# A change to a kernel

A Trainium2 kernel in raw Bass. Each change is traced through the code before it is run; then its result is given, and at the end why.

## The inputs

From the reference program:

~~~python
kernel_name = 'mk_macaron_d1_jaxref_r4_77d11f'
_drawn_inputs = setup_inputs
def setup_inputs(seed: int=0):
    np.random.seed(seed)
    _w = jnp.asarray
    def _L0_attn_setup():
        import jax, jax.numpy as jnp
        import numpy as np
        D_MODEL = 512
        N_HEAD = 16
        HEAD_DIM = D_MODEL // N_HEAD
        SCALE = 1.0 / HEAD_DIM ** 0.5
        key = jax.random.key(seed)
        kx, kq, kk, kv, ko = jax.random.split(key, 5)
        std = 1.0 / np.sqrt(D_MODEL)
        return {'x': jax.random.normal(kx, (2, 512, D_MODEL), dtype=jnp.float32), 'w_q': jax.random.normal(kq, (D_MODEL, D_MODEL), dtype=jnp.float32) * std, 'w_k': jax.random.normal(kk, (D_MODEL, D_MODEL), dtype=jnp.float32) * std, 'w_v': jax.random.normal(kv, (D_MODEL, D_MODEL), dtype=jnp.float32) * std, 'w_o': jax.random.normal(ko, (D_MODEL, D_MODEL), dtype=jnp.float32) * std}
    _L0_attn_in = _L0_attn_setup()
    def _L0_ffn_setup():
        import jax, jax.numpy as jnp
        import numpy as np
        @jax.custom_vjp
        def ste_sign(x):
            return jnp.sign(x)
        def _ste_fwd(x):
            return (jnp.sign(x), None)
        def _ste_bwd(_, g):
            return (g,)
        ste_sign.defvjp(_ste_fwd, _ste_bwd)
        D_MODEL = 512
        D_HIDDEN = 2048
        key = jax.random.key(seed)
        k_x, k_up, k_dn = jax.random.split(key, 3)
        x = jax.random.normal(k_x, (2, 512, D_MODEL), dtype=jnp.float32)
        up_weight = jax.random.normal(k_up, (D_HIDDEN, D_MODEL), dtype=jnp.float32) * 0.02
        down_weight = jax.random.normal(k_dn, (D_MODEL, D_HIDDEN), dtype=jnp.float32) * 0.02
        up_scale = jnp.ones((D_HIDDEN,), dtype=jnp.float32)
        down_scale = jnp.ones((D_MODEL,), dtype=jnp.float32)
        output_scale = jnp.ones((1,), dtype=jnp.float32)
        return {'x': x, 'up_weight': up_weight, 'down_weight': down_weight, 'up_scale': up_scale, 'down_scale': down_scale, 'output_scale': output_scale}
    _L0_ffn_in = _L0_ffn_setup()
    _d = {'L0_attn_x': _L0_attn_in['x'], 'L0_attn_w_q': _L0_attn_in['w_q'], 'L0_attn_w_k': _L0_attn_in['w_k'], 'L0_attn_w_v': _L0_attn_in['w_v'], 'L0_attn_w_o': _L0_attn_in['w_o'], 'L0_ffn_up_weight': _L0_ffn_in['up_weight'], 'L0_ffn_down_weight': _L0_ffn_in['down_weight'], 'L0_ffn_up_scale': _L0_ffn_in['up_scale'], 'L0_ffn_down_scale': _L0_ffn_in['down_scale'], 'L0_ffn_output_scale': _L0_ffn_in['output_scale']}
    _x0 = _d['L0_attn_x']
    _d['L0_attn_x'] = jax.random.normal(jax.random.fold_in(jax.random.key(seed), 1), (2, 2048, 512), dtype=_x0.dtype)
    del _x0
    return _d
def setup_inputs(seed=0):
    import zlib
    import numpy as np
    out = dict(_drawn_inputs(seed))
    spreads = {'L0_ffn_up_scale': (1.0, 0.2), 'L0_ffn_down_scale': (1.0, 0.2)}
    factors = {'L0_attn_w_q': 8.0, 'L0_attn_w_k': 8.0, 'L0_attn_w_v': 8.0, 'L0_attn_w_o': 8.0}
    for name, (base, spread) in spreads.items():
        noise = np.random.default_rng([zlib.crc32(name.encode()), seed]).standard_normal(out[name].shape)
        drawn = base * np.exp(spread * noise) if base else spread * noise
        out[name] = jnp.asarray(drawn.astype(out[name].dtype))
    for name, factor in factors.items():
        out[name] = (out[name] * factor).astype(out[name].dtype)
    return out
~~~

## The kernel

This version passes the check below. Parts that the changes do not touch are left out, as marked.

~~~python
import concourse.bass as bass
from concourse import mybir
from contextlib import ExitStack
F32 = mybir.dt.float32
F32R = mybir.dt.float32r
ALU = mybir.AluOpType
ACT = mybir.ActivationFunctionType
AX = mybir.AxisListType
P = 128
BATCH, SEQ, D, HID = 2, 2048, 512, 2048
TOK = BATCH * SEQ
HEADS, HD = 16, 32
SCALE = 1.0 / HD ** 0.5
EPS = 1e-5
CH = 512
NCH = TOK // CH
DT = D // P
HT = HID // P
KT = SEQ // P
QC = SEQ // CH
NH = BATCH * HEADS
PARTS3 = ((0, 0), (0, 1), (1, 0))
def f32(ap):
    return ap.bitcast(F32)
NV, NA = 16, 3
class Norm:
    def __init__(self, nc, ctx, tag, ones_mean):
        def sb(n, shape, dt=F32):
            return ctx.enter_context(nc.sbuf_tensor(f"{tag}_{n}", shape, dt))
        self.nc, self.ones = nc, ones_mean
# ... lines 31 to 37 stand in the diff
        self.work = sb("work", [P, DT, CH])
        self.mean_ps = ctx.enter_context(nc.psum_tensor(f"{tag}_mean", [P, CH], F32))
        self.var_ps = ctx.enter_context(nc.psum_tensor(f"{tag}_varps", [P, CH], F32))
        self.dve = ctx.enter_context(nc.semaphore(f"{tag}_norm_dve"))
        self.act = ctx.enter_context(nc.semaphore(f"{tag}_norm_act"))
        self.pe = ctx.enter_context(nc.semaphore(f"{tag}_norm_pe"))
    def vector(self, dve, k, m, x, lo, hi):
# ... lines 45 to 55 left out
        elif k == 4:
            dve.wait_ge(self.pe, m * 2 + 1)
            mean = self.mean_ps[:].unsqueeze(1).to_broadcast([P, DT, CH])
            ins = nc.vector.tensor_tensor(self.cent[:], x, mean, ALU.subtract)
        elif k == 5:
            dve.wait_ge(self.act, m * NA + 1)
            ins = nc.vector.tensor_tensor(self.pair[:], self.work[:, 0:2, :], self.work[:, 2:4, :], ALU.add)
# ... lines 63 to 71 stand in the diff
        elif k == 10:
            dve.wait_ge(self.act, m * NA + 2)
            ins = nc.vector.reciprocal(self.inv[:], self.std[:])
        elif k == 11:
            ins = nc.vector.scalar_tensor_tensor(self.tmp[:], self.var[:], -0.5, self.inv[:], ALU.mult, ALU.mult)
# ... lines 77 to 87 left out
    def scalar(self, act, k, m, hi):
        nc = self.nc
        act.wait_ge(self.dve, m * NV + (5, 10, 15)[k])
        if k == 0:
            ins = nc.scalar.activation(self.work[:], self.cent[:], ACT.Square)
        elif k == 1:
            ins = nc.scalar.activation(self.std[:], self.var[:], ACT.Sqrt)
        else:
            ins = nc.scalar.activation(hi, self.work[:], ACT.Copy)
        ins.then_inc(self.act, 1)
    def tensor(self, pe, k, m):
# ... lines 99 to 110 stand in the diff
        def ps(n):
# ... lines 112 to 186 stand in the diff
                        for ht in range(HT):
# ... lines 188 to 211 stand in the diff
                        for ht in range(HT):
                            act.wait_ge(up_ready, n * HT + ht + 1)
                            act.wait_ge(hid_ready, n * HT + ht + 1)
                            nc.scalar.activation(hid[:, ht % RAW, :], up_ps[ht % 2][:], ACT.Relu,
                                                 scale=vecs["up"][:, ht:ht + 1])
# ... lines 217 to 280 stand in the diff
        stored = [sem(f"stored{i}") for i in range(RING)]
        NT = 12
        PER = 80
        BEFORE = (16, 48, 80)
        with nc.Block() as block:
            @block.sync
# ... lines 287 to 298 stand in the diff
                        for t in range(NT):
                            sp.wait_ge(out_read, RING + n * NT + t + 1)
                            s = t % RING
                            if t < 8:
                                rows = slice((t % 4) * P, (t % 4 + 1) * P)
                                for part, src in ((0, o_hi), (1, o_lo)):
                                    dst = qk_parts[t // 4][part][rows, bass.ds(n * CH, CH)]
                                    sp.dma_start(dst, f32(src[:, s, :])).then_inc(stored[s], 16)
# ... lines 307 to 314 stand in the diff
                for s in range(RING):
                    sp.wait_ge(stored[s], PER * NCH + 16)
            DVE_AT = {0: (0, 1, 2, 3), 3: (4,), 5: (5, 6, 7, 8), 7: (9,), 8: (10,), 9: (11, 12, 13, 14), 11: (15,)}
            ACT_AT = {3: 0, 7: 1, 10: 2}
            PE_AT = {2: 0, 7: 1}
# ... lines 320 to 333 stand in the diff
                        for t in range(NT):
                            s = t % RING
                            if t < 8:
                                dve.wait_ge(act_read, n * 8 + t + 1)
                                nc.vector.tensor_tensor(o_lo[:, s, :], out_ps[s][:], f32(o_hi[:, s, :]),
                                                        ALU.subtract).then_inc(out_read, 1)
                            else:
                                dve.wait_ge(stored[s], n * PER + BEFORE[2])
                                dve.wait_ge(out_ready, n * NT + t + 1)
# ... lines 343 to 358 stand in the diff
                        for t in range(NT):
                            s = t % RING
                            if t < 8:
                                act.wait_ge(stored[s], n * PER + BEFORE[t // 4])
# ... lines 363 to 386 stand in the diff
                                        left, right = w[a][:, which, dt, i * P:(i + 1) * P], act_parts[b][:, dt, :]
                                    else:
                                        left, right = act_parts[b][:, dt, i * P:(i + 1) * P], w[a][:, which, dt, :]
                                    ins = nc.tensor.matmul(out_ps[t % RING][:], left, right,
                                                           start=(dt == 0 and (a, b) == (0, 0)),
# ... lines 392 to 402 stand in the diff
    PR = 8
    SR, MR = 3, 3
# ... lines 405 to 408 left out
    with ExitStack() as ctx:
        def sb(n, shape, dt=F32):
            return ctx.enter_context(nc.sbuf_tensor(f"att_{n}", shape, dt))
        def ps(n):
            return ctx.enter_context(nc.psum_tensor(f"att_{n}", [P, CH], F32))
        def sem(n):
            return ctx.enter_context(nc.semaphore(f"att_{n}"))
# ... lines 416 to 418 left out
        prob = [sb(f"p{i}", [P, SEQ]) for i in range(PR)]
# ... lines 420 to 430 left out
        loaded = [sem(f"loaded{i}") for i in range(NB)]
        ones_set = sem("ones_set")
        m_ready, m_read = sem("m_ready"), sem("m_read")
        neg_dve, neg_pe = sem("neg_dve"), sem("neg_pe")
        neg_loaded = sem("neg_loaded")
        s_ready, exp_done = sem("s_ready"), sem("exp_done")
        p_used = sem("p_used")
# ... lines 438 to 443 stand in the diff
        def freed(i):
            return i - 3 + 1 if i >= 3 else max(u for u in range(UNITS) if u % 3 == i % 3) - UNITS + 1
        with nc.Block() as block:
            def groups(eng, body):
                body(0, True, False)
# ... lines 449 to 452 left out
            def _(sp):
                def load(b, row, col):
                    for which, st in ((0, q_st[b]), (1, k_st[b])):
                        for i, part in enumerate(((0, 0, 1), (0, 1, 0))[which]):
                            sp.dma_start(f32(st[i * HD:(i + 1) * HD, :]),
                                         qk_parts[which][part][bass.ds(row, HD), bass.ds(col, SEQ)]).then_inc(loaded[b], 16)
                    sp.dma_start(v_st[b][:], v_scr[bass.ds(col, SEQ), bass.ds(row, HD)].rearrange("(t p) d -> p t d", p=P)
                                 ).then_inc(loaded[b], 16)
# ... lines 461 to 465 left out
                def normalise(H, row, col):
# ... lines 467 to 470 left out
                    sp.dma_start(tot_t[:], sums_scr.rearrange("a (b c) -> (a b) c", c=KT)).then_inc(tail, 16)
                    sp.wait_ge(div, 2 * H + 1)
                    sp.dma_start(inv_scr.rearrange("a (b c) -> (a b) c", c=KT), inv_t[:]).then_inc(tail, 16)
                    sp.wait_ge(tail, T * H + 48)
                    for c in range(QC):
                        sp.dma_start(inv_b[c * HD:(c + 1) * HD, :], inv_scr[c:c + 1, :].to_broadcast([HD, CH])).then_inc(tail, 16)
                    sp.wait_ge(div, 2 * H + 2)
                    for c in range(QC):
# ... lines 479 to 484 stand in the diff
                        H = NB * g + j
                        if not (last and j):
                            sp.wait_ge(s_ready, 64 * H)
                            sp.wait_ge(p_used, PR + KT * H)
                            X = H + 3
                            load((j + 3) % NB, X % HEADS * HD, X // HEADS * SEQ)
                        if not (first and j == 0):
                            Y = H - 1
                            normalise(Y, Y % HEADS * HD, Y // HEADS * SEQ)
                        if not (last and j == NB - 1):
                            max_rows((j + 1) % NB, H + 1)
# ... lines 496 to 498 left out
            @block.gpsimd
            def _(pool):
# ... lines 501 to 506 stand in the diff
                        for i, kt in enumerate(POOLED):
                            if i == 0:
                                continue
                            pool.wait_ge(exp_done, SR + 64 * H + 4 * kt + 4)
                            if i == 1:
                                if not (first and j < 2):
                                    pool.wait_ge(t_ready, H - 1)
                                a = prob[POOLED[0] % PR]
                            else:
                                pool.wait_ge(summed, NA_ * (H + 1) + i - 1)
                                a = acc[j % 2]
                            nc.gpsimd.tensor_tensor(acc[j % 2][:], a[:], prob[kt % PR][:], ALU.add).then_inc(summed, 1)
# ... lines 519 to 567 left out
                dve.wait_ge(tail, 176 * (NH - 1) + 112)
                nc.vector.tensor_tensor(fin[:], un[:], inv_b[:], ALU.mult).then_inc(div, 1)
# ... lines 570 to 575 stand in the diff
                        act.wait_ge(div, 2 * H)
                    nc.scalar.activation(un[:], o_ps[:], ACT.Copy).then_inc(evac, 1)
                def copy_sums(H):
# ... lines 579 to 581 left out
                    nc.scalar.activation(total[:], t_ps[:], ACT.Copy).then_inc(evac, 1)
# ... lines 583 to 604 left out
            def _(pe):
# ... lines 606 to 688 left out
                                maxima(b, T, qt, 3)
                groups(pe, body)
# ... lines 691 to 751 stand in the diff
                def pair(cp, last):
                    for j in range(2):
# ... lines 754 to 784 stand in the diff
        def sb(n, shape, dt=F32):
            return ctx.enter_context(nc.sbuf_tensor(n, shape, dt))
        def dram(n, shape, dt=F32):
            return nc.dram_tensor(n, shape, dt, kind="Internal").ap()
        x1, x2 = dram("x_after_ffn", [P, DT, TOK]), dram("x_after_attention", [P, DT, TOK])
        qk_parts = [[dram(f"{n}_{part}", [D, TOK]) for part in ("hi", "lo")] for n in ("q", "k")]
        v_scr = dram("v_rows", [TOK, D])
        att = dram("attention_out", [D, TOK])
        sums_scr, inv_scr = dram("prob_sums", [QC, CH]), dram("prob_inverse", [QC, CH])
        ones_mean = sb("ones_mean", [P, P], F32R)
        ones_sum = sb("ones_sum", [P, HD])
        ident = sb("ident", [P, P])
        up_s, down_s, out_s = sb("up_s", [P, HT]), sb("down_s", [P, DT]), sb("out_s", [P, 1])
        vecs = {"up": up_s, "down": down_s}
# ... lines 799 to 801 left out
        with nc.Block() as block:
# ... lines 803 to 808 left out
            def _(pool):
                nc.gpsimd.memset(f32(ones_mean[:]), 1.0 / D)
                nc.gpsimd.memset(ones_sum[:], 1.0)
                nc.gpsimd.memset(ident[:], 0.0).then_inc(const_set, 1)
# ... lines 813 to 816 left out
            def _(dve):
                dve.wait_ge(const_loaded, 48)
# ... lines 819 to 829 stand in the diff
    from concourse import bacc
    from concourse.bass_utils import run_bass_kernel_spmd
# ... lines 832 to 836 left out
        "xT": tiles(x.reshape(TOK, D).T),
        "w_qT": tiles(np.asarray(L0_attn_w_q).T),
        "w_kT": tiles(np.asarray(L0_attn_w_k).T),
        "w_vT": tiles(np.asarray(L0_attn_w_v).T),
        "w_oT": tiles(np.asarray(L0_attn_w_o).T),
        "upT": tiles(np.asarray(L0_ffn_up_weight).T),
        "downT": tiles(np.asarray(L0_ffn_down_weight).T),
# ... lines 844 to 849 left out
    out = nc.dram_tensor("outT", (P, DT, TOK), F32, kind="ExternalOutput").ap()
# ... lines 851 to 854 left out
~~~

## The check

Each version is built for the chip and then run in the instruction-level simulator with its race detector on. The run must end, and the outputs must be finite and agree with the reference within bounds. A version can fail by a data race, a semaphore race, a deadlock, NaN or inf, wrong values, a read of memory that it has not written, or a refusal by the build. The simulator fills memory that was never written with NaN and refuses most reads of bytes that still belong to an earlier tile. The race detector takes semaphore waits and drains, with what follows from them, as order. Queue order serves between TensorE's matmuls and transposes, except in the row-tile case below; on another engine it does not order a compute instruction's write after an earlier compute instruction's read, whatever the distance. It also counts as data races, when nothing orders them, two engines on one PSUM bank and 32-partition quadrant, reads included; two matmuls from different row tiles of one tiling mode into one bank and quadrant; and two Pool instructions in which different Q7 cores both read or both write the same 16 partitions, the cores being counted from each operand's start partition. A wait on an engine's compute instruction covers its earlier compute instructions. Most reads of SBUF or PSUM bytes last written under another tensor's name are refused, padding included.

## Change 1, to the kernel above

~~~diff
--- before.py
+++ after.py
@@ -31,7 +31,6 @@
         self.pair = sb("pair", [P, 2, CH])
         self.sum = sb("sum", [P, CH])
         self.sum_hi, self.sum_lo = sb("sum_hi", [P, CH], F32R), sb("sum_lo", [P, CH], F32R)
-        self.sq_hi, self.sq_lo = sb("sq_hi", [P, CH], F32R), sb("sq_lo", [P, CH], F32R)
         self.var, self.std = sb("var", [P, CH]), sb("std", [P, CH])
         self.inv, self.tmp = sb("inv", [P, CH]), sb("tmp", [P, CH])
         self.cent = sb("cent", [P, DT, CH])
@@ -63,9 +62,9 @@
         elif k == 6:
             ins = nc.vector.tensor_tensor(self.sum[:], self.pair[:, 0, :], self.pair[:, 1, :], ALU.add)
         elif k == 7:
-            ins = nc.vector.tensor_copy(self.sq_hi[:], self.sum[:])
+            ins = nc.vector.tensor_copy(self.sum_hi[:], self.sum[:])
         elif k == 8:
-            ins = nc.vector.tensor_tensor(self.sq_lo[:], self.sum[:], f32(self.sq_hi[:]), ALU.subtract)
+            ins = nc.vector.tensor_tensor(self.sum_lo[:], self.sum[:], f32(self.sum_hi[:]), ALU.subtract)
         elif k == 9:
             dve.wait_ge(self.pe, m * 2 + 2)
             ins = nc.vector.tensor_scalar(self.var[:], self.var_ps[:], EPS, None, ALU.add)
@@ -99,12 +98,46 @@
         nc = self.nc
         pe.wait_ge(self.dve, m * NV + (4, 9)[k])
         out = (self.mean_ps, self.var_ps)[k]
-        hi, lo = ((self.sum_hi, self.sum_lo), (self.sq_hi, self.sq_lo))[k]
-        nc.tensor.matmul(out[:], self.ones[:], hi[:], start=True, stop=False)
-        nc.tensor.matmul(out[:], self.ones[:], lo[:], start=False, stop=True).then_inc(self.pe, 1)
+        nc.tensor.matmul(out[:], self.ones[:], self.sum_hi[:], start=True, stop=False)
+        nc.tensor.matmul(out[:], self.ones[:], self.sum_lo[:], start=False, stop=True).then_inc(self.pe, 1)
+class Stream:
+    def __init__(self, nc, ctx, tag, ones_mean):
+        def sb(n, dt=F32):
+            return ctx.enter_context(nc.sbuf_tensor(f"{tag}_{n}", [P, DT, CH], dt))
+        self.x = [sb(f"x{i}") for i in range(2)]
+        self.out = sb("out")
+        self.hi = [sb(f"hi{i}", F32R) for i in range(2)]
+        self.lo = [sb(f"lo{i}", F32R) for i in range(2)]
+        self.norm = Norm(nc, ctx, tag, ones_mean)
+        self.loaded = [ctx.enter_context(nc.semaphore(f"{tag}_loaded{i}")) for i in range(2)]
+        self.stored = ctx.enter_context(nc.semaphore(f"{tag}_stored"))
+    def load(self, sp, j, src, n):
+        sp.dma_start(self.x[j][:], chunk(src, n)).then_inc(self.loaded[j], 16)
+    def vector_norm(self, dve, k, m, j):
+        self.norm.vector(dve, k, m, self.x[j][:], self.lo[j][:], self.hi[j][:])
+    def scalar_norm(self, act, k, m, j):
+        self.norm.scalar(act, k, m, self.hi[j][:])
+class Signs:
+    def __init__(self, nc, ctx, tag, up_raw, down_raw, stages):
+        self.nc, self.up_raw, self.down_raw, self.stages = nc, up_raw, down_raw, stages
+        self.up = ctx.enter_context(nc.sbuf_tensor(f"{tag}_up_w", [P, DT, HID], F32R))
+        self.down = ctx.enter_context(nc.sbuf_tensor(f"{tag}_down_w", [P, HT, D], F32R))
+        self.loaded = [ctx.enter_context(nc.semaphore(f"{tag}_sign_loaded{i}")) for i in range(2)]
+        self.made = ctx.enter_context(nc.semaphore(f"{tag}_sign_made"))
+    def stage(self, q):
+        return self.stages[q % 2][:].rearrange("p a b -> p (a b)")
+    def load(self, sp, q):
+        if q >= 2:
+            sp.wait_ge(self.made, q - 1)
+        src = self.up_raw[:, q, :] if q < 4 else self.down_raw[:, 4 * (q - 4):4 * (q - 3), :].rearrange("p a b -> p (a b)")
+        sp.dma_start(self.stage(q), src).then_inc(self.loaded[q % 2], 16)
+    def make(self, act, q):
+        act.wait_ge(self.loaded[q % 2], 16 * (q // 2 + 1))
+        dst = self.up[:, q, :] if q < 4 else self.down[:, 4 * (q - 4):4 * (q - 3), :].rearrange("p a b -> p (a b)")
+        self.nc.scalar.activation(dst, self.stage(q), ACT.Sign).then_inc(self.made, 1)
 def chunk(ap, n):
     return ap[:, :, bass.ds(n * CH, CH)]
-def ffn_phase(nc, tag, x_in, x_out, up_raw, down_raw, vecs, ones_mean):
+def ffn_phase(nc, tag, st, signs, first_norm, x_in, x_out, next_in, m0, l0, vecs, qkv_stage=None):
     with ExitStack() as ctx:
         def sb(n, shape, dt=F32):
             return ctx.enter_context(nc.sbuf_tensor(f"{tag}_{n}", shape, dt))
@@ -112,75 +145,65 @@
             return ctx.enter_context(nc.psum_tensor(f"{tag}_{n}", [P, CH], F32))
         def sem(n):
             return ctx.enter_context(nc.semaphore(f"{tag}_{n}"))
-        up_w = sb("up_w", [P, DT, HID], F32R)
-        down_w = sb("down_w", [P, HT, D], F32R)
-        x = [sb(f"x{i}", [P, DT, CH]) for i in range(2)]
-        xh = [sb(f"xh{i}", [P, DT, CH], F32R) for i in range(2)]
-        xl = [sb(f"xl{i}", [P, DT, CH], F32R) for i in range(2)]
         RING, RAW = 4, 2
         hid_hi, hid_lo = sb("hid_hi", [P, RING, CH], F32R), sb("hid_lo", [P, RING, CH], F32R)
         hid = sb("hid", [P, RAW, CH])
-        norm = Norm(nc, ctx, tag, ones_mean)
+        norm, x, parts = st.norm, st.x, (st.hi, st.lo)
         up_ps = [ps(f"up{i}") for i in range(2)]
         down_ps = [ps(f"down{i}") for i in range(DT)]
-        x_loaded = [sem(f"x_loaded{i}") for i in range(2)]
-        x_stored = [sem(f"x_stored{i}") for i in range(2)]
-        w_loaded = [sem(f"w_loaded{i}") for i in range(4)]
-        w_neg, w_sign = sem("w_neg"), sem("w_sign")
         up_ready = sem("up_ready")
         up_read = sem("up_read")
         hid_ready = sem("hid_ready")
         hid_used = sem("hid_used")
         down_read = sem("down_read")
+        out_stored = sem("out_stored")
         LAG = 3
+        DVE_AT = {1: (0, 1), 2: (2, 3), 4: (4,), 6: (5, 6), 7: (7, 8), 9: (9,), 11: (10,),
+                  12: (11, 12, 13), 13: (14,), 15: (15,)}
+        ACT_AT = {4: 0, 9: 1, 13: 2}
+        PE_AT = {3: 0, 8: 1}
+        NP = NCH // 2
         with nc.Block() as block:
-            NP = NCH // 2
-            def xstage(q):
-                return (norm.cent if q % 2 == 0 else norm.work)[:].rearrange("p a b -> p (a b)")
+            def pairs(eng, body):
+                with eng.Fori(0, NP - 1) as cp:
+                    body(cp, False)
+                body(NP - 1, True)
+            def ahead(last, j):
+                return next_in is not None or not (last and j)
             @block.sync
             def _(sp):
-                for q in range(4):
-                    if q >= 2:
-                        sp.wait_ge(w_sign, 2 * (q - 1))
-                    sp.dma_start(xstage(q), up_raw[:, q, :]).then_inc(w_loaded[q], 16)
-                for q in range(4):
-                    sp.wait_ge(w_sign, 2 * (q + 3))
-                    sp.dma_start(xstage(q), down_raw[:, 4 * q:4 * q + 4, :].rearrange("p a b -> p (a b)")).then_inc(w_loaded[q], 16)
-                for i in range(2):
-                    sp.dma_start(x[i][:], chunk(x_in, i)).then_inc(x_loaded[i], 16)
+                sp.sem_inc(out_stored, 16)
+                if first_norm:
+                    st.load(sp, 0, x_in, 0)
+                    for q in range(8):
+                        signs.load(sp, q)
+                    sp.wait_ge(signs.made, 8)
+                    st.load(sp, 1, x_in, 1)
+                    if qkv_stage:
+                        for w, raw in enumerate(qkv_stage["raw"]):
+                            sp.dma_start(qkv_stage["buf"][:, w], raw).then_inc(qkv_stage["loaded"], 16)
+                else:
+                    st.load(sp, 1, x_in, 1)
                 def pair(cp, last):
                     for j in range(2):
-                        sp.wait_ge(down_read, 2 * cp + j + 2)
-                        sp.dma_start(chunk(x_out, 2 * cp + j), x[j][:]).then_inc(x_stored[j], 16)
+                        n = 2 * cp + j
+                        sp.wait_ge(down_read, n + 2)
                         if not last:
-                            sp.wait_ge(x_stored[j], 16 * cp + 16)
-                            sp.dma_start(x[j][:], chunk(x_in, 2 * cp + j + 2)).then_inc(x_loaded[j], 16)
-                with sp.Fori(0, NP - 1) as cp:
-                    pair(cp, False)
-                pair(NP - 1, True)
-                for j in range(2):
-                    sp.wait_ge(x_stored[j], 16 * NP)
-            DVE_AT = {0: (0, 1), 1: (2, 3), 5: (4,), 7: (5, 6), 8: (7, 8), 11: (9,), 12: (10,),
-                      13: (11, 12, 13), 14: (14,), 15: (15,)}
-            ACT_AT = {5: 0, 11: 1, 14: 2}
-            PE_AT = {3: 0, 10: 1}
+                            st.load(sp, j, x_in, n + 2)
+                        elif j == 0 and next_in is not None:
+                            sp.wait_ge(out_stored, 32)
+                            st.load(sp, 0, next_in, 0)
+                        sp.dma_start(chunk(x_out, n), st.out[:]).then_inc(out_stored, 16)
+                pairs(sp, pair)
+                sp.wait_ge(out_stored, 16 * NCH + 16)
             @block.vector
             def _(dve):
                 dve.sem_inc(hid_ready, RAW)
                 dve.sem_inc(down_read, 1)
-                for q in range(8):
-                    dve.wait_ge(w_loaded[q % 4], 16 * (q // 4 + 1))
-                    st = xstage(q)
-                    dst = up_w[:, q, :] if q < 4 else down_w[:, 4 * (q - 4):4 * (q - 3), :].rearrange("p a b -> p (a b)")
-                    if q:
-                        dve.wait_ge(w_sign, 2 * q)
-                    nc.vector.tensor_scalar(dst, st, 0.0, None, ALU.is_lt).then_inc(w_sign, 1)
-                    dve.wait_ge(w_sign, 2 * q + 1)
-                    nc.vector.scalar_tensor_tensor(dst, st, 0.0, f32(dst), ALU.is_gt, ALU.subtract).then_inc(w_sign, 1)
-                dve.wait_ge(w_sign, 16)
-                dve.wait_ge(x_loaded[0], 16)
-                for k in range(NV):
-                    norm.vector(dve, k, 0, x[0][:], xl[0][:], xh[0][:])
+                if first_norm:
+                    dve.wait_ge(st.loaded[0], 16)
+                    for k in range(NV):
+                        st.vector_norm(dve, k, m0, 0)
                 def pair(cp, last):
                     for j in range(2):
                         n = 2 * cp + j
@@ -188,24 +211,33 @@
                             dve.wait_ge(up_read, 2 + n * HT + ht + 1)
                             nc.vector.tensor_tensor(hid_lo[:, ht % RING, :], hid[:, ht % RAW, :],
                                                     f32(hid_hi[:, ht % RING, :]), ALU.subtract).then_inc(hid_ready, 1)
-                            if not (last and j):
-                                if ht == 0:
-                                    dve.wait_ge(x_loaded[1 - j], 16 * (cp + j) + 16)
+                            if ahead(last, j):
+                                if ht == 1:
+                                    dve.wait_ge(st.loaded[1 - j], 16 * (cp + j) + 16 + 8 * l0)
                                 for k in DVE_AT.get(ht, ()):
-                                    norm.vector(dve, k, n + 1, x[1 - j][:], xl[1 - j][:], xh[1 - j][:])
+                                    st.vector_norm(dve, k, n + 1 + m0, 1 - j)
                         dve.wait_ge(hid_used, RING + n * HT + HT)
+                        dve.wait_ge(out_stored, 16 * n + 16)
                         for dt in range(DT):
-                            ins = nc.vector.scalar_tensor_tensor(x[j][:, dt, :], down_ps[dt][:], vecs["down"][:, dt:dt + 1],
+                            ins = nc.vector.scalar_tensor_tensor(st.out[:, dt, :], down_ps[dt][:], vecs["down"][:, dt:dt + 1],
                                                                  x[j][:, dt, :], ALU.mult, ALU.add)
                         ins.then_inc(down_read, 1)
-                with dve.Fori(0, NP - 1) as cp:
-                    pair(cp, False)
-                pair(NP - 1, True)
+                pairs(dve, pair)
             @block.scalar
             def _(act):
                 act.sem_inc(up_read, 2)
-                for k in range(NA):
-                    norm.scalar(act, k, 0, xh[0][:])
+                if first_norm:
+                    for q in range(2):
+                        signs.make(act, q)
+                    st.scalar_norm(act, 0, m0, 0)
+                    for q in range(2, 4):
+                        signs.make(act, q)
+                    st.scalar_norm(act, 1, m0, 0)
+                    for q in range(4, 6):
+                        signs.make(act, q)
+                    st.scalar_norm(act, 2, m0, 0)
+                    for q in range(6, 8):
+                        signs.make(act, q)
                 def pair(cp, last):
                     for j in range(2):
                         n = 2 * cp + j
@@ -217,64 +249,58 @@
                             act.wait_ge(hid_used, n * HT + ht + 1)
                             nc.scalar.activation(hid_hi[:, ht % RING, :], up_ps[ht % 2][:], ACT.Relu,
                                                  scale=vecs["up"][:, ht:ht + 1]).then_inc(up_read, 1)
-                            if ht in ACT_AT and not (last and j):
-                                norm.scalar(act, ACT_AT[ht], n + 1, xh[1 - j][:])
-                with act.Fori(0, NP - 1) as cp:
-                    pair(cp, False)
-                pair(NP - 1, True)
+                            if ht in ACT_AT and ahead(last, j):
+                                st.scalar_norm(act, ACT_AT[ht], n + 1 + m0, 1 - j)
+                pairs(act, pair)
             @block.tensor
             def _(pe):
                 pe.sem_inc(hid_used, RING)
-                norm.tensor(pe, 0, 0)
-                norm.tensor(pe, 1, 0)
-                pe.wait_ge(w_sign, 16)
+                if first_norm:
+                    norm.tensor(pe, 0, m0)
+                    norm.tensor(pe, 1, m0)
+                pe.wait_ge(signs.made, 4)
                 def pair(cp, last):
                     for j in range(2):
                         n = 2 * cp + j
-                        pe.wait_ge(norm.dve, NV * (n + 1))
+                        pe.wait_ge(norm.dve, NV * (n + 1 + m0))
                         for ht in range(HT + LAG):
                             if ht < HT:
                                 pe.wait_ge(up_read, n * HT + ht + 1)
                                 for dt in range(DT):
-                                    for part in (xh, xl):
-                                        ins = nc.tensor.matmul(up_ps[ht % 2][:], up_w[:, dt, ht * P:(ht + 1) * P],
-                                                               part[j][:, dt, :], start=(dt == 0 and part is xh),
-                                                               stop=(dt == DT - 1 and part is xl))
+                                    for i, part in enumerate(parts):
+                                        ins = nc.tensor.matmul(up_ps[ht % 2][:], signs.up[:, dt, ht * P:(ht + 1) * P],
+                                                               part[j][:, dt, :], start=(dt == 0 and i == 0),
+                                                               stop=(dt == DT - 1 and i == 1))
                                 ins.then_inc(up_ready, 1)
-                            if ht in PE_AT and not (last and j):
-                                norm.tensor(pe, PE_AT[ht], n + 1)
+                            if ht in PE_AT and ahead(last, j):
+                                norm.tensor(pe, PE_AT[ht], n + 1 + m0)
                             h = ht - LAG
                             if h >= 0:
                                 if h == 0:
                                     pe.wait_ge(down_read, n + 1)
+                                if h % 4 == 0 and first_norm:
+                                    pe.wait_ge(signs.made, 5 + h // 4)
                                 pe.wait_ge(hid_ready, RAW + n * HT + h + 1)
                                 for dt in range(DT):
-                                    for part in (hid_hi, hid_lo):
-                                        ins = nc.tensor.matmul(down_ps[dt][:], down_w[:, h, dt * P:(dt + 1) * P],
-                                                               part[:, h % RING, :], start=(h == 0 and part is hid_hi),
-                                                               stop=(h == HT - 1 and part is hid_lo))
+                                    for i, part in enumerate((hid_hi, hid_lo)):
+                                        ins = nc.tensor.matmul(down_ps[dt][:], signs.down[:, h, dt * P:(dt + 1) * P],
+                                                               part[:, h % RING, :], start=(h == 0 and i == 0),
+                                                               stop=(h == HT - 1 and i == 1))
                                 ins.then_inc(hid_used, 1)
-                with pe.Fori(0, NP - 1) as cp:
-                    pair(cp, False)
-                pair(NP - 1, True)
-def qkv_phase(nc, x_in, w_raw, qk_parts, v_scr, ones_mean):
+                pairs(pe, pair)
+def qkv_phase(nc, st, x_in, m0, l0, w_st, w_loaded, qk_parts, v_scr):
     with ExitStack() as ctx:
         def sb(n, shape, dt=F32):
             return ctx.enter_context(nc.sbuf_tensor(f"qkv_{n}", shape, dt))
         def sem(n):
             return ctx.enter_context(nc.semaphore(f"qkv_{n}"))
         w_hi, w_lo = sb("w_hi", [P, 3, DT, D], F32R), sb("w_lo", [P, 3, DT, D], F32R)
-        w_st = sb("w_st", [P, DT, D])
-        x = [sb(f"x{i}", [P, DT, CH]) for i in range(2)]
-        xh = [sb(f"xh{i}", [P, DT, CH], F32R) for i in range(2)]
-        xl = [sb(f"xl{i}", [P, DT, CH], F32R) for i in range(2)]
-        norm = Norm(nc, ctx, "qkv", ones_mean)
+        norm, xh, xl = st.norm, st.hi, st.lo
         RING = 4
         o_hi, o_lo = sb("o_hi", [P, RING, CH], F32R), sb("o_lo", [P, RING, CH], F32R)
         o_v = sb("o_v", [P, RING, CH])
         out_ps = [ctx.enter_context(nc.psum_tensor(f"qkv_o{i}", [P, CH], F32)) for i in range(RING)]
-        x_loaded = [sem(f"x_loaded{i}") for i in range(2)]
-        w_loaded, w_split = sem("w_loaded"), sem("w_split")
+        w_rounded, w_split = sem("w_rounded"), sem("w_split")
         out_ready = sem("out_ready")
         act_read = sem("act_read")
         out_read = sem("out_read")
@@ -287,12 +313,7 @@
             def _(sp):
                 for s in range(RING):
                     sp.sem_inc(stored[s], 16)
-                for i in range(2):
-                    sp.dma_start(x[i][:], chunk(x_in, i)).then_inc(x_loaded[i], 16)
-                for w in range(3):
-                    if w:
-                        sp.wait_ge(w_split, 2 * w)
-                    sp.dma_start(w_st[:], w_raw[w]).then_inc(w_loaded, 16)
+                st.load(sp, 1, x_in, 1)
                 def pair(cp, last):
                     for j in range(2):
                         n = 2 * cp + j
@@ -307,8 +328,8 @@
                             else:
                                 sp.dma_start(v_scr[bass.ds(n * CH + (t - 8) * P, P), :], o_v[:, s, :]).then_inc(stored[s], 16)
                         if not last:
-                            sp.wait_ge(norm.dve, NV * (n + 1))
-                            sp.dma_start(x[j][:], chunk(x_in, n + 2)).then_inc(x_loaded[j], 16)
+                            sp.wait_ge(norm.dve, NV * (n + 1 + m0))
+                            st.load(sp, j, x_in, n + 2)
                 with sp.Fori(0, NCH // 2 - 1) as cp:
                     pair(cp, False)
                 pair(NCH // 2 - 1, True)
@@ -320,14 +341,9 @@
             @block.vector
             def _(dve):
                 dve.sem_inc(out_read, RING)
-                dve.wait_ge(x_loaded[0], 16)
                 for w in range(3):
-                    dve.wait_ge(w_loaded, 16 * w + 16)
-                    nc.vector.tensor_copy(w_hi[:, w], w_st[:]).then_inc(w_split, 1)
-                    dve.wait_ge(w_split, 2 * w + 1)
-                    nc.vector.tensor_tensor(w_lo[:, w], w_st[:], f32(w_hi[:, w]), ALU.subtract).then_inc(w_split, 1)
-                for k in range(NV):
-                    norm.vector(dve, k, 0, x[0][:], xl[0][:], xh[0][:])
+                    dve.wait_ge(w_rounded, w + 1)
+                    nc.vector.tensor_tensor(w_lo[:, w], w_st[:, w], f32(w_hi[:, w]), ALU.subtract).then_inc(w_split, 1)
                 def pair(cp, last):
                     for j in range(2):
                         n = 2 * cp + j
@@ -343,16 +359,17 @@
                                 nc.vector.tensor_copy(o_v[:, s, :], out_ps[s][:]).then_inc(out_read, 1)
                             if not (last and j):
                                 if t == 0:
-                                    dve.wait_ge(x_loaded[1 - j], 16 * (cp + j) + 16)
+                                    dve.wait_ge(st.loaded[1 - j], 16 * (cp + j) + 16 + 8 * l0)
                                 for k in DVE_AT.get(t, ()):
-                                    norm.vector(dve, k, n + 1, x[1 - j][:], xl[1 - j][:], xh[1 - j][:])
+                                    st.vector_norm(dve, k, n + 1 + m0, 1 - j)
                 with dve.Fori(0, NCH // 2 - 1) as cp:
                     pair(cp, False)
                 pair(NCH // 2 - 1, True)
             @block.scalar
             def _(act):
-                for k in range(NA):
-                    norm.scalar(act, k, 0, xh[0][:])
+                act.wait_ge(w_loaded, 48)
+                for w in range(3):
+                    nc.scalar.activation(w_hi[:, w], w_st[:, w], ACT.Copy).then_inc(w_rounded, 1)
                 def pair(cp, last):
                     for j in range(2):
                         n = 2 * cp + j
@@ -363,24 +380,23 @@
                                 act.wait_ge(out_ready, n * NT + t + 1)
                                 nc.scalar.activation(o_hi[:, s, :], out_ps[s][:], ACT.Copy).then_inc(act_read, 1)
                             if t in ACT_AT and not (last and j):
-                                norm.scalar(act, ACT_AT[t], n + 1, xh[1 - j][:])
+                                st.scalar_norm(act, ACT_AT[t], n + 1 + m0, 1 - j)
                 with act.Fori(0, NCH // 2 - 1) as cp:
                     pair(cp, False)
                 pair(NCH // 2 - 1, True)
             @block.tensor
             def _(pe):
-                norm.tensor(pe, 0, 0)
-                norm.tensor(pe, 1, 0)
-                pe.wait_ge(w_split, 6)
                 w = (w_hi, w_lo)
                 def pair(cp, last):
                     for j in range(2):
                         n = 2 * cp + j
                         act_parts = (xh[j], xl[j])
-                        pe.wait_ge(norm.dve, NV * (n + 1))
+                        pe.wait_ge(norm.dve, NV * (n + 1 + m0))
                         for t in range(NT):
+                            which, i = t // 4, t % 4
+                            if i == 0:
+                                pe.wait_ge(w_split, which + 1)
                             pe.wait_ge(out_read, n * NT + t + 1)
-                            which, i = t // 4, t % 4
                             for dt in range(DT):
                                 for a, b in PARTS3:
                                     if which < 2:
@@ -392,11 +408,11 @@
                                                            stop=(dt == DT - 1 and (a, b) == (1, 0)))
                             ins.then_inc(out_ready, 1)
                             if t in PE_AT and not (last and j):
-                                norm.tensor(pe, PE_AT[t], n + 1)
+                                norm.tensor(pe, PE_AT[t], n + 1 + m0)
                 with pe.Fori(0, NCH // 2 - 1) as cp:
                     pair(cp, False)
                 pair(NCH // 2 - 1, True)
-def attention_phase(nc, qk_parts, v_scr, att, sums_scr, inv_scr, ident, ones_sum):
+def attention_phase(nc, qk_parts, v_scr, att, sums_scr, inv_scr, ident, ones_sum, wo_raw, wo):
     NB = 4
     KQ, KM = 3 * HD, 3 * HD + 2
     LEAD, LAG = 3, 2
@@ -438,6 +454,7 @@
         summed = sem("summed")
         t_ready, evac = sem("t_ready"), sem("evac")
         tail = sem("tail")
+        wo_loaded, wo_done = sem("wo_loaded"), sem("wo_done")
         div = sem("div")
         def adds_before(kt):
             return max(1, POOLED.index(kt))
@@ -479,6 +496,7 @@
                         sp.dma_start(att[bass.ds(row, HD), bass.ds(col + c * CH, CH)], fin[c * HD:(c + 1) * HD, :]).then_inc(tail, 16)
                 for b in range(3):
                     load(b, b * HD, 0)
+                sp.dma_start(prob[PR - 1][:], wo_raw.rearrange("p a b -> p (a b)")).then_inc(wo_loaded, 16)
                 max_rows(0, 0)
                 def body(g, first, last):
                     for j in range(NB):
@@ -501,6 +519,10 @@
                 for b in range(NB):
                     nc.gpsimd.memset(f32(k_st[b][KQ:KM, :]), 1.0).then_inc(ones_set, 1)
                 pool.sem_inc(summed, NA_)
+                pool.wait_ge(ones_set, NB)
+                pool.wait_ge(wo_done, 1)
+                nc.gpsimd.tensor_tensor(wo[1][:].rearrange("p a b -> p (a b)"), prob[PR - 1][:],
+                                        f32(wo[0][:].rearrange("p a b -> p (a b)")), ALU.subtract).then_inc(wo_done, 1)
                 def body(g, first, last):
                     for j in range(NB):
                         H = NB * g + j
@@ -570,6 +592,9 @@
             @block.scalar
             def _(act):
                 act.sem_inc(exp_done, SR)
+                act.wait_ge(wo_loaded, 16)
+                nc.scalar.activation(wo[0][:].rearrange("p a b -> p (a b)"), prob[PR - 1][:], ACT.Copy).then_inc(wo_done, 1)
+                act.wait_ge(wo_done, 2)
                 def copy_out(H):
                     act.wait_ge(p_used, PR + KT * H + KT)
                     if not isinstance(H, int) or H > 0:
@@ -691,61 +716,69 @@
                 for kt in range(KT - LAG, KT):
                     out_tile(NH - 1, NB - 1, kt)
                 pooled_sums(NH - 1, (NH - 1) % 2)
-def oproj_phase(nc, att, x_in, w_raw, x_out):
+def oproj_phase(nc, st, signs, att, x_in, wo, x_out):
     with ExitStack() as ctx:
-        def sb(n, shape, dt=F32):
-            return ctx.enter_context(nc.sbuf_tensor(f"op_{n}", shape, dt))
         def sem(n):
             return ctx.enter_context(nc.semaphore(f"op_{n}"))
-        w_st = sb("w_st", [P, DT, D])
-        w = (sb("w_hi", [P, DT, D], F32R), sb("w_lo", [P, DT, D], F32R))
-        a = [sb(f"a{i}", [P, DT, CH]) for i in range(2)]
-        parts = [(sb(f"ah{i}", [P, DT, CH], F32R), sb(f"al{i}", [P, DT, CH], F32R)) for i in range(2)]
-        x = [sb(f"x{i}", [P, DT, CH]) for i in range(2)]
-        out_ps = [[ctx.enter_context(nc.psum_tensor(f"op_o{i}_{t}", [P, CH], F32)) for t in range(DT)] for i in range(2)]
-        w_loaded, w_split = sem("w_loaded"), sem("w_split")
+        a = [ctx.enter_context(nc.sbuf_tensor(f"op_a{i}", [P, DT, CH], F32)) for i in range(2)]
+        parts = [(st.hi[i], st.lo[i]) for i in range(2)]
+        out_ps = [ctx.enter_context(nc.psum_tensor(f"op_o{i}", [P, CH], F32)) for i in range(DT)]
         a_loaded = [sem(f"a_loaded{i}") for i in range(2)]
-        x_loaded = [sem(f"x_loaded{i}") for i in range(2)]
-        x_stored = [sem(f"x_stored{i}") for i in range(2)]
         hi_done, lo_done = sem("hi_done"), sem("lo_done")
-        ready, added = sem("ready"), sem("added")
+        ready = sem("ready")
+        added = sem("added")
+        out_stored = sem("out_stored")
         with nc.Block() as block:
+            NP = NCH // 2
+            def pairs(eng, body):
+                with eng.Fori(0, NP - 1) as cp:
+                    body(cp, False)
+                body(NP - 1, True)
             @block.sync
             def _(sp):
-                sp.dma_start(w_st[:], w_raw).then_inc(w_loaded, 16)
-                def load(j, n):
+                sp.sem_inc(out_stored, 16)
+                def load_a(j, n):
                     sp.dma_start(a[j][:], chunk(att, n)).then_inc(a_loaded[j], 16)
-                    sp.dma_start(x[j][:], chunk(x_in, n)).then_inc(x_loaded[j], 16)
-                load(0, 0)
-                load(1, 1)
+                for j in range(2):
+                    load_a(j, j)
+                    st.load(sp, j, x_in, j)
+                for q in range(2):
+                    signs.load(sp, q)
                 def pair(cp, last):
                     for j in range(2):
                         n = 2 * cp + j
-                        sp.wait_ge(added, n + 3)
-                        sp.dma_start(chunk(x_out, n), x[j][:]).then_inc(x_stored[j], 16)
+                        sp.wait_ge(lo_done, n + 1)
                         if not last:
-                            sp.wait_ge(x_stored[j], 16 * cp + 16)
-                            load(j, n + 2)
-                with sp.Fori(0, NCH // 2 - 1) as cp:
-                    pair(cp, False)
-                pair(NCH // 2 - 1, True)
-                for j in range(2):
-                    sp.wait_ge(x_stored[j], 16 * (NCH // 2))
+                            load_a(j, n + 2)
+                        sp.wait_ge(added, DT * (n + 2))
+                        if not last:
+                            st.load(sp, j, x_in, n + 2)
+                        elif j == 0:
+                            sp.wait_ge(out_stored, 32)
+                            st.load(sp, 0, x_out, 0)
+                        sp.dma_start(chunk(x_out, n), st.out[:]).then_inc(out_stored, 16)
+                for cp in range(NP):
+                    pair(cp, cp == NP - 1)
+                    if cp < NP - 1:
+                        for q in (2 * cp + 2, 2 * cp + 3):
+                            signs.load(sp, q)
+                sp.wait_ge(out_stored, 16 * NCH + 16)
             @block.scalar
             def _(act):
-                with act.Fori(0, NCH // 2) as cp:
+                for cp in range(NP):
                     for j in range(2):
                         n = 2 * cp + j
                         act.wait_ge(a_loaded[j], 16 * cp + 16)
-                        act.wait_ge(ready, 2 * cp + 2)
+                        act.wait_ge(ready, DT * n + DT)
                         nc.scalar.activation(parts[j][0][:], a[j][:], ACT.Copy).then_inc(hi_done, 1)
+                        if not (cp == 0 and j == 0):
+                            signs.make(act, n - 1)
+                signs.make(act, 7)
+                for k in range(NA):
+                    st.scalar_norm(act, k, 0, 0)
             @block.vector
             def _(dve):
-                dve.sem_inc(added, 2)
-                dve.wait_ge(w_loaded, 16)
-                nc.vector.tensor_copy(w[0][:], w_st[:]).then_inc(w_split, 1)
-                dve.wait_ge(w_split, 1)
-                nc.vector.tensor_tensor(w[1][:], w_st[:], f32(w[0][:]), ALU.subtract).then_inc(w_split, 1)
+                dve.sem_inc(added, DT)
                 def split(j, n):
                     dve.wait_ge(hi_done, n + 1)
                     nc.vector.tensor_tensor(parts[j][1][:], a[j][:], f32(parts[j][0][:]), ALU.subtract).then_inc(lo_done, 1)
@@ -754,31 +787,34 @@
                         n = 2 * cp + j
                         if not (last and j):
                             split(1 - j, n + 1)
-                        dve.wait_ge(x_loaded[j], 16 * cp + 16)
-                        dve.wait_ge(ready, n + 3)
+                        dve.wait_ge(st.loaded[j], 16 * cp + 16)
+                        dve.wait_ge(out_stored, 16 * n + 16)
                         for t in range(DT):
-                            ins = nc.vector.tensor_tensor(x[j][:, t, :], out_ps[j][t][:], x[j][:, t, :], ALU.add)
-                        ins.then_inc(added, 1)
+                            dve.wait_ge(ready, DT * (n + 2) + t + 1)
+                            nc.vector.tensor_tensor(st.out[:, t, :], out_ps[t][:], st.x[j][:, t, :], ALU.add).then_inc(added, 1)
                 split(0, 0)
-                with dve.Fori(0, NCH // 2 - 1) as cp:
-                    pair(cp, False)
-                pair(NCH // 2 - 1, True)
+                pairs(dve, pair)
+                dve.wait_ge(signs.made, 8)
+                dve.wait_ge(st.loaded[0], 16 * NP + 16)
+                for k in range(NV):
+                    st.vector_norm(dve, k, 0, 0)
             @block.tensor
             def _(pe):
-                pe.sem_inc(ready, 2)
-                pe.wait_ge(w_split, 2)
-                with pe.Fori(0, NCH // 2) as cp:
+                pe.sem_inc(ready, 2 * DT)
+                with pe.Fori(0, NP) as cp:
                     for j in range(2):
                         n = 2 * cp + j
                         pe.wait_ge(lo_done, n + 1)
-                        pe.wait_ge(added, 2 * cp + 2)
                         for t in range(DT):
+                            pe.wait_ge(added, DT * n + t + 1)
                             for dt in range(DT):
                                 for p, q in PARTS3:
-                                    ins = nc.tensor.matmul(out_ps[j][t][:], w[p][:, dt, t * P:(t + 1) * P], parts[j][q][:, dt, :],
+                                    ins = nc.tensor.matmul(out_ps[t][:], wo[p][:, dt, t * P:(t + 1) * P], parts[j][q][:, dt, :],
                                                            start=(dt == 0 and (p, q) == (0, 0)),
                                                            stop=(dt == DT - 1 and (p, q) == (1, 0)))
-                        ins.then_inc(ready, 1)
+                            ins.then_inc(ready, 1)
+                st.norm.tensor(pe, 0, 0)
+                st.norm.tensor(pe, 1, 0)
 def macaron_kernel(nc, xT, w_qT, w_kT, w_vT, w_oT, upT, downT, up_scale, down_scale, output_scale, outT):
     ctx = ExitStack()
     with ctx:
@@ -819,11 +855,22 @@
                 nc.vector.tensor_scalar(down_s[:], down_s[:], out_s[:, 0:1], 0.5, ALU.mult, ALU.mult).then_inc(scale_set, 1)
                 dve.wait_ge(scale_set, 1)
                 dve.wait_ge(const_set, 2)
-        ffn_phase(nc, "ffn1", xT, x1, upT, downT, vecs, ones_mean)
-        qkv_phase(nc, x1, (w_qT, w_kT, w_vT), qk_parts, v_scr, ones_mean)
-        attention_phase(nc, qk_parts, v_scr, att, sums_scr, inv_scr, ident, ones_sum)
-        oproj_phase(nc, att.rearrange("(t p) n -> p t n", p=P), x1, w_oT, x2)
-        ffn_phase(nc, "ffn2", x2, outT, upT, downT, vecs, ones_mean)
+        with ExitStack() as span:
+            st = Stream(nc, span, "s1", ones_mean)
+            w_st = span.enter_context(nc.sbuf_tensor("qkv_raw", [P, 3, DT, D], F32))
+            w_loaded = span.enter_context(nc.semaphore("qkv_raw_loaded"))
+            with ExitStack() as part:
+                signs = Signs(nc, part, "ffn1", upT, downT, (st.out, st.x[1]))
+                ffn_phase(nc, "ffn1", st, signs, True, xT, x1, x1, 0, 0, vecs,
+                          {"raw": (w_qT, w_kT, w_vT), "buf": w_st, "loaded": w_loaded})
+            qkv_phase(nc, st, x1, NCH, NCH, w_st, w_loaded, qk_parts, v_scr)
+        with ExitStack() as span:
+            wo = [span.enter_context(nc.sbuf_tensor(f"wo_{part}", [P, DT, D], F32R)) for part in ("hi", "lo")]
+            attention_phase(nc, qk_parts, v_scr, att, sums_scr, inv_scr, ident, ones_sum, w_oT, wo)
+            st = Stream(nc, span, "s2", ones_mean)
+            signs = Signs(nc, span, "ffn2", upT, downT, (st.norm.cent, st.norm.work))
+            oproj_phase(nc, st, signs, att.rearrange("(t p) n -> p t n", p=P), x1, wo, x2)
+            ffn_phase(nc, "ffn2", st, signs, False, x2, outT, None, 0, NCH, vecs)
 def kernel(L0_attn_x, L0_attn_w_q, L0_attn_w_k, L0_attn_w_v, L0_attn_w_o, L0_ffn_up_weight, L0_ffn_down_weight,
            L0_ffn_up_scale, L0_ffn_down_scale, L0_ffn_output_scale):
     import numpy as np
~~~

### Trace

1. Hunks in order.
- Norm: `sq_hi/sq_lo` go; k=7, 8 and both matmuls use `sum_hi/sum_lo`.
- New `Stream` (x, out, hi, lo, norm, `loaded`) and `Signs` (two stages, `loaded`, `made`).
- `ffn_phase`: output in `st.out`, signs made by ScalarE, norm of a next phase's chunk 0, offsets `m0`, `l0`, new slots `DVE_AT`, `ACT_AT`, `PE_AT`.
- `qkv_phase`: weights from `w_st` [P,3,DT,D], `w_rounded`, `w_split` up to 3.
- Attention: `prob[7]` stages w_o; ScalarE and Pool write `wo`.
- `oproj_phase`: four PSUM banks, finer `ready`/`added`, signs interleaved, first ffn2 norm at the end.
- `macaron_kernel`: lifetimes.

2. Norm reuse. Can k=7 write `sum_hi` while the mean matmuls or k=3 still read it? k=4 waits `self.pe, m * 2 + 1`, and PE's increment follows `wait_ge(self.dve, m*NV+4)`. So k=3 and both mean matmuls precede k=4. In the next norm, writing the pair must follow the variance matmuls; k=9 waits `m * 2 + 2`. Both reuses close.

3. ffn1 startup. `signs` stages are `st.out` (even q) and `st.x[1]` (odd q). Load q waits `made >= q-1`, meaning make q-2 finished; each `loaded[i]` has one DMA in flight. ScalarE makes 0 and 1, then norm step 0 at dve 5, makes 2 and 3, step 1 at dve 10, and so on. VectorE needs only `st.loaded[0] >= 16` to start; PE runs both norms before `made >= 4`. No cycle. `st.load(sp, 1, ...)` follows `made >= 8`. Does VectorE overwrite `st.out` under a sign read? Its n=0 write waits `hid_used >= 4+16`, after PE at h=12 waited `made >= 5+3`. Closed.

4. Chunk loop. `down_read` starts at 1 and is n+2 after chunk n. Sync waits n+2, then reloads x[j] and stores `st.out`. VectorE waits `out_stored >= 16n+16` before its write: 16 at n=0 from the `sem_inc`, 32 at n=1 after store 0, 128 at n=7. Only one store is in flight, so full multiples are unambiguous, matching the DMA page's warning about shared semaphores. At n=6 Sync waits `out_stored >= 32`, so chunk 0 of x1 has landed before it is read, and `down_read >= 8` frees x[0].

5. Norm offsets. Waits on `st.loaded`: n=0 asks loaded[1] 16; n=1 asks loaded[0] 32 (chunk 2); n=7 asks loaded[0] 16*4+16=80, the loads being chunks 0, 2, 4, 6 and x1's 0, five in all. ffn1 runs m=0..8. In qkv, `m0=8`: PE first asks NV*9, already met; n=0 asks loaded[1] 16+64=80, four old loads plus one; n=1 asks loaded[0] 32+64=96, the sixth. Sync reloads x[j] at NV*(n+9), when norm n is over. Counts agree.

6. Do the new slots deadlock?
- VectorE k3 at ht 2, PE norm 0 at 3 needs 4: met without up tile 3's consumer.
- k4 at 4 and ScalarE 0 at 4 (needs 5): ScalarE has already issued hi tile 4, which VectorE needs.
- k5 at 6; k8 at 7; PE norm 1 at 8 needs 9. VectorE ht 7 needs ScalarE ht 7, which asks `hid_used` 8 = 4 initial plus h=0..3, done at PE step 6.
- k9 at 9 with ScalarE 1 at 9 needing 10; k10 at 11; k14 at 13 with ScalarE 2 at 13 needing 15; k15 at 15.
Every producer slot comes no later than its consumer, and same-slot ones come after the needed hidden tile. hi[0] is written for m=n+1 while PE reads hi[1]; PE's reads of the preceding chunk ended at VectorE's `hid_used` wait, and ScalarE inherits that through norm.dve. No cycle and no race.

7. qkv weights. Three DMAs on `w_loaded`; ScalarE waits the total, 48. Each Copy increments `w_rounded`; VectorE waits w+1; PE waits `w_split >= which+1`. `w_st` is written under its own name in ffn1 and read under it. Fine.

8. Attention. DMA into `prob[7]` [P,2048]; ScalarE waits 16, writes `wo[0]`, wo_done=1; Pool waits 1, writes `wo[1]`, wo_done=2; ScalarE waits 2 before any exp may overwrite `prob[7]`. Pool's earlier memset starts at partition 96, so other Q7 cores write those partitions than in a full-height operation. `pool.wait_ge(ones_set, NB)` orders them. All Pool operands are SBUF, none in PSUM. A float32r output from Pool is new in the printed lines; the Trainium skill does not say anything against it, which leaves slight doubt. Uses of `prob` in left-out lines are not judged.

9. oproj data. `ready` starts at 8, and is 8+4n+t+1 after PE tile t; VectorE waits exactly that. `added` starts at 4; PE tile t waits 4n+t+1, which is VectorE's read of chunk n-1 tile t. ScalarE waits 4n+4: n=0,1 immediate, n=2 asks 12, PE chunk 0 complete, so parts[0] is free. `load_a` follows `lo_done >= n+1`, which covers both readers. Store n waits 4(n+2), all four adds. PE and VectorE never share a bank unordered.

10. oproj signs. ScalarE makes n-1 after its Copy of chunk n. Sync loads q=2,3 after pair 0, needing made 1 and 2, from ScalarE at n=1 and n=2. Does ScalarE n=3, blocking in make(2), stall pair 0? Pair 0 needs added 12, VectorE n=1, which splits chunk 2: hi_done 3, issued before make(2). Middle: pair 1 needs hi chunk 4, reached after make(2), whose load was issued before pair 1. q=4,5 need made 3, 4 from n=3, 4. Pair 2 needs hi chunk 6, after make(4), loaded. q=6,7 need 5, 6, from n=5, 6. Pair 3 needs hi 7, after make(5). Closed.

11. Ending of oproj. VectorE waits `made >= 8` before using cent/work, which were stages, and loaded[0] 16*4+16=80: four x1 chunks plus x2 chunk 0, read after `out_stored >= 32`. VectorE has waited ready 40, so PE has finished every `st.hi/lo` read before the norm rewrites [0]. ScalarE's `scalar_norm` inherits this through norm.dve.

12. ffn2: m=0 exists, `l0=8` gives loaded[1] 80 and loaded[0] 96 as in step 5; `ahead` is false only at n=7 with `next_in` None. `made` is already 8.

13. Space. ffn1: Stream 56 + Norm 34 + `qkv_raw` 24 + signs 64 + hidden 20 = 198 KiB, plus about 1.2 KiB of printed constants, under roughly 208. qkv: 90+24+48+24=186. oproj: 90+64+16+16=186. ffn2: 190. Attention grows by 16 KiB; its declarations are partly left out, so no total can be formed. PSUM: ffn 2+2+4=8 banks, qkv 6, oproj 6; the second Stream is created after attention ends, so attention keeps its banks.

14. Values. ACT.Sign gives -1, 0 or 1, as the two compares did; the 0.5, scales and residual are unchanged, with the residual now written to `st.out` from x[j].

15. No fault is found. The riskiest access is the read of x2 chunk 0 into x[0] during the last oproj pair, closed by `sp.wait_ge(out_stored, 32)` and `added >= 32`. Residual doubt lies in attention's space and Pool's float32r write. The forecast is a pass.

Verdict before the run: it passes the check (chance of passing: 84 in 100).

### Result

The version passed the check.

## Why change 1 passed

A near version failed with a data race:

~~~text
RaceCondition: Serialization hazard (Pool instruction with Q7 core 0 writing SBUF partitions 96-111 then Pool instruction with Q7 core 6 writing SBUF partitions 96-111): the earlier instruction is Pool instruction #13 and engine Pool is only synchronized with Pool instructions through #9 when the current instruction issues; two Q7 cores both reading, or both writing, the same 16 SBUF partitions at the same time can corrupt data and hang the Pool engine (seen on trn2 hardware). Make the Pool engine wait for the earlier instruction's completion before it issues the current one.
Earlier instruction:
[cut]
~~~

From that version to this one:

~~~diff
--- before.py
+++ after.py
@@ -520,4 +520,5 @@
                     nc.gpsimd.memset(f32(k_st[b][KQ:KM, :]), 1.0).then_inc(ones_set, 1)
                 pool.sem_inc(summed, NA_)
+                pool.wait_ge(ones_set, NB)
                 pool.wait_ge(wo_done, 1)
                 nc.gpsimd.tensor_tensor(wo[1][:].rearrange("p a b -> p (a b)"), prob[PR - 1][:],
~~~

The easiest place to break was the new Pool subtract into `wo[1]` in the attention phase. Just before it, Pool runs four `nc.gpsimd.memset(f32(k_st[b][KQ:KM, :]), 1.0)`. KQ is 3 * 32 = 96, so each memset starts at partition 96, and Q7 core 0 serves partitions 96-111. The subtract spans all 128 partitions from 0, so core 6 writes 96-111. The buffers differ, but the same 16 partitions are written by two cores.

`pool.wait_ge(wo_done, 1)` covers ScalarE's rounding, not Pool's own memsets. What keeps the order is `pool.wait_ge(ones_set, NB)`: each of the four memsets adds 1, so the wait for 4 needs all of them complete.

The near version lacks exactly that line. Its message names core 0 then core 6 on partitions 96-111, with Pool synchronised only through #9 while the earlier write is #13. The printed part names no buffers; the pair is likely the last memset and the subtract.

The deciding rule comes from the message: two Q7 cores must not both write the same 16 partitions at once, and Pool must wait for the earlier completion. The GPSIMD page of the Trainium skill supplies the ground, that consecutive Pool instructions are no barrier between cores. This version was run only in the simulator; on a chip it is not run.

The trace in hindsight. The forecast was right. Step 8 decided it: it placed the memset at partition 96, saw that other Q7 cores serve those partitions in a full-height operation, and closed it with `pool.wait_ge(ones_set, NB)`. Step 15 ranked a different access, the x2 read, as riskiest. Recounted, the `loaded` values 80 and 96, `ready` 40, `added` 32 and the 198 KiB of ffn1 all hold. The result settles two open doubts for build and simulator: attention's space in step 13, whose declarations are partly left out, and the float32r output from Pool in step 8.

To carry over. When a full-height Pool instruction is added after Pool instructions that start at another partition, count the Q7 cores from each start and look for a wait on the earlier ones' own semaphore. A wait on another engine's semaphore covers them only if that engine's increment itself depends on them.
